# A change to a kernel

A Trainium2 kernel in Tile. Each change is traced through the code before it is run; then its result is given, and at the end why.

## The reference

~~~python
import numpy as np
import jax
import jax.numpy as jnp
def _softmax(x, axis=-1):
    return jax.nn.softmax(x, axis=axis)
def _gelu(x):
    return jax.nn.gelu(x, approximate=True)
def _silu(x):
    return jax.nn.silu(x)
def _sigmoid(x):
    return jax.nn.sigmoid(x)
def _layernorm(x, axis=-1, eps=1e-05):
    m = jnp.mean(x, axis=axis, keepdims=True)
    v = jnp.var(x, axis=axis, keepdims=True)
    return (x - m) / jnp.sqrt(v + eps)
def _scatter_add(tgt, idx, src, axis=0):
    return tgt.at[idx].add(src)
def _segment_sum(src, seg, n):
    return jax.ops.segment_sum(src, seg, n)
kernel_name = 'mk_gnn_preln_d1_gnn_r8_e85c33'
def setup_inputs(seed: int=0):
    np.random.seed(seed)
    _w = jnp.asarray
    def _rec_inputs():
        import jax
        import jax.numpy as jnp
        _gk = jax.random.key(seed)
        x = -6.415e-05 + 1 * jax.random.normal(jax.random.fold_in(_gk, 1), (1250, 1024), jnp.float32)
        src = jax.random.randint(jax.random.fold_in(_gk, 2), (20000,), 0, 1250, jnp.int32)
        dst = jax.random.randint(jax.random.fold_in(_gk, 3), (20000,), 0, 1250, jnp.int32)
        _o = jnp.argsort(dst, stable=True)
        src = src[_o]
        dst = dst[_o]
        edge_type_8 = jax.random.randint(jax.random.fold_in(_gk, 12), (20000,), 0, 8, jnp.int32)
        return (x, src, dst, edge_type_8)
    x, src, dst, edge_type_8 = _rec_inputs()
    def _L0_gnn_setup():
        import jax, jax.numpy as jnp
        import numpy as np
        N, D, R, E = (1250, 1024, 8, 10000)
        def _rgcn(x, edge_index, edge_type, weight, root, bias):
            src, dst = (edge_index[0], edge_index[1])
            msgs = x[src]
            out = x @ root + bias
            n = x.shape[0]
            for r in range(weight.shape[0]):
                mask = (edge_type == r).astype(x.dtype)
                sums = jax.ops.segment_sum(msgs * mask[:, None], dst, num_segments=n)
                cnt = jax.ops.segment_sum(mask, dst, num_segments=n)
                mean = sums / jnp.maximum(cnt, 1.0)[:, None]
                out = out + mean @ weight[r]
            return out
        key = jax.random.key(seed)
        ks = jax.random.split(key, 8)
        s = 1.0 / np.sqrt(D)
        x = jax.random.normal(ks[0], (N, D), dtype=jnp.float32)
        edge_index = jax.random.randint(ks[1], (2, E), 0, N, dtype=jnp.int64)
        edge_type = jax.random.randint(ks[2], (E,), 0, R, dtype=jnp.int64)
        weight = jax.random.normal(ks[3], (R, D, D), dtype=jnp.float32) * s
        root = jax.random.normal(ks[4], (D, D), dtype=jnp.float32) * s
        bias = jnp.zeros((D,), dtype=jnp.float32)
        w_gate = jax.random.normal(ks[5], (2 * D, D), dtype=jnp.float32) * (1.0 / np.sqrt(2 * D))
        b_gate = jnp.zeros((D,), dtype=jnp.float32)
        return {'x': x, 'edge_index': edge_index, 'edge_type': edge_type, 'weight': weight, 'root': root, 'bias': bias, 'w_gate': w_gate, 'b_gate': b_gate}
    _L0_gnn_all = _L0_gnn_setup()
    _L0_gnn_in = {k: v for k, v in _L0_gnn_all.items() if k in ('weight', 'root', 'bias', 'w_gate', 'b_gate')}
    del _L0_gnn_all
    return {'x': x, 'src': src, 'dst': dst, 'edge_type_8': edge_type_8, 'L0_gnn_weight': _L0_gnn_in['weight'], 'L0_gnn_root': _L0_gnn_in['root'], 'L0_gnn_bias': _L0_gnn_in['bias'], 'L0_gnn_w_gate': _L0_gnn_in['w_gate'], 'L0_gnn_b_gate': _L0_gnn_in['b_gate']}
def reference(x, src, dst, edge_type_8, L0_gnn_weight, L0_gnn_root, L0_gnn_bias, L0_gnn_w_gate, L0_gnn_b_gate):
    import jax
    import jax.numpy as jnp
    def _L0_gnn_ref(x, edge_index, edge_type, weight, root, bias, w_gate, b_gate):
        import jax, jax.numpy as jnp
        import numpy as np
        N, D, R, E = (1250, 1024, 8, 10000)
        def _rgcn(x, edge_index, edge_type, weight, root, bias):
            src, dst = (edge_index[0], edge_index[1])
            msgs = x[src]
            out = x @ root + bias
            n = x.shape[0]
            for r in range(weight.shape[0]):
                mask = (edge_type == r).astype(x.dtype)
                sums = jax.ops.segment_sum(msgs * mask[:, None], dst, num_segments=n)
                cnt = jax.ops.segment_sum(mask, dst, num_segments=n)
                mean = sums / jnp.maximum(cnt, 1.0)[:, None]
                out = out + mean @ weight[r]
            return out
        u = _rgcn(x, edge_index, edge_type, weight, root, bias)
        z = jnp.concatenate([u, x], axis=1) @ w_gate + b_gate
        h = jnp.tanh(u) * z + x * (1.0 - z)
        return h
    edge_index = jnp.stack([src, dst])
    h = jnp.maximum(_layernorm(x, axis=-1), 0.0)
    x = x + _L0_gnn_ref(h, edge_index, edge_type_8, L0_gnn_weight, L0_gnn_root, L0_gnn_bias, L0_gnn_w_gate, L0_gnn_b_gate)
    return x
_drawn_inputs = setup_inputs
def setup_inputs(seed=0):
    import zlib
    import numpy as np
    out = dict(_drawn_inputs(seed))
    spreads = {'L0_gnn_bias': (0.0, 0.1), 'L0_gnn_b_gate': (0.0, 0.1)}
    factors = {}
    for name, (base, spread) in spreads.items():
        noise = np.random.default_rng([zlib.crc32(name.encode()), seed]).standard_normal(out[name].shape)
        drawn = base * np.exp(spread * noise) if base else spread * noise
        out[name] = jnp.asarray(drawn.astype(out[name].dtype))
    for name, factor in factors.items():
        out[name] = (out[name] * factor).astype(out[name].dtype)
    return out
~~~

## The kernel

This version passes the check below. Parts that the changes do not touch are left out, as marked.

~~~python
from contextlib import ExitStack
from itertools import zip_longest
import concourse.bass as bass
import concourse.tile as tile
from concourse import mybir
from concourse.masks import make_identity
from concourse._compat import with_exitstack
F32 = mybir.dt.float32
BF16 = mybir.dt.bfloat16
I32 = mybir.dt.int32
I16 = mybir.dt.int16
U16 = mybir.dt.uint16
AF = mybir.ActivationFunctionType
OP = mybir.AluOpType
AX = mybir.AxisListType
EPS = 1e-5
@with_exitstack
def tile_rgcn_highway(
    ctx: ExitStack,
    tc: tile.TileContext,
    x: bass.AP,
    src: bass.AP,
    dst: bass.AP,
    etype: bass.AP,
    weight: bass.AP,
    root: bass.AP,
    bias: bass.AP,
    w_gate: bass.AP,
    b_gate: bass.AP,
    out: bass.AP,
):
    nc = tc.nc
    eng = mybir.EngineType
    ctx.enter_context(tc.manual_schedule(
        engines={eng.PE, eng.DVE, eng.Activation, eng.Pool, eng.SP}))
    P = 128
    N, D = x.shape
    R = weight.shape[0]
    E = src.shape[0]
    KC = D // P
    KQ = KC // 2
    Q = D // 2
    H = Q // 2
    ND = -(-N // P)
    NP = ND // 2
    NCH = -(-E // P)
    EL = E - (P - 1) * NCH
    G = 2
    R0 = (0, 5, R)
    K = ((28, 14, 13, 12, 11, 10, 9, 8, 7, 6), (20, 10, 8, 7, 7, 6, 5, 5, 4, 3))
# ... lines 51 to 59 stand in the diff
    KEYS = ND * P
    NHI = G * ND
    FAR = 1 << 20
    CG = 4
    WIN = 64
    BEFORE = -4000
    GOT = 5
    UB = 4
    LATE = 4
    IDLE = 12
    A11, A12, A22, S1, S2, S3, S4 = range(7)
    A21 = S3
    ORDER = (A11, A12, S2, S3, S1, S4, A22)
    no_wait = mybir.DependencyQuery.ANY_SYNC
    def nrows(d):
        return min(P, N - d * P)
    def block(d):
        return slice(d * P, d * P + nrows(d))
    const = ctx.enter_context(tc.tile_pool(name="const", bufs=1))
    keep = ctx.enter_context(tc.tile_pool(name="keep", bufs=1))
    wpool = ctx.enter_context(tc.tile_pool(name="wpool", bufs=1))
    rows = ctx.enter_context(tc.tile_pool(name="rows", bufs=4))
    dram = ctx.enter_context(tc.tile_pool(name="dram", bufs=1, space=bass.MemoryType.DRAM))
    psum = ctx.enter_context(tc.tile_pool(name="psum", bufs=1, space=bass.MemoryType.PSUM))
    h_dram = dram.tile([N, D], F32, name="h_dram")
    u_dram = [dram.tile([N, D], F32, name=f"u_dram{g}") for g in range(G - 1)]
    hr_dram = dram.tile([N, D], F32, name="hr_dram")
    z_dram = dram.tile([N, D], F32, name="z_dram")
    xh_dram = dram.tile([N, D], F32, name="xh_dram")
    last_dram = dram.tile([N, D], F32, name="last_dram")
    codes_dram = dram.tile([WIN + NCH * P], I16, name="codes_dram")
    y = [dram.tile([(R0[g + 1] - R0[g]) * N, D], F32, name=f"y{g}") for g in range(G)]
    table = dram.tile([G * KEYS * SLOTS, 1], I32, name="table")
    table_more = dram.tile([G * KEYS * MORE, 1], I32, name="table_more")
    edges_dram = dram.tile([3, P, NCH], F32, name="edges_dram")
    lefts_dram = dram.tile([7, P, KQ * Q], F32, name="lefts_dram")
    val_dram = dram.tile([G, KEYS], F32, name="val_dram")
    node_dram = [dram.tile([KEYS, 1], I32, name=f"node_dram{g}") for g in range(G)]
    def bank():
        return psum.tile([P, 512], F32, name="ps", bufs=4)
    def touch(b):
        of = ident.bitcast(BF16)[:, :P]
        nc.tensor.matmul(b.rearrange("p (c k) -> p c k", c=CG), of,
                         of[:, None, :].to_broadcast([P, CG, P]), start=True, stop=True)
    def sum_bank(name="ps_n"):
        return psum.tile([P, CG, P], F32, name=name, bufs=1).rearrange("p c k -> p (c k)")
    def lead():
        return psum.tile([P, 512], F32, name="ps_b", bufs=2)
    wbuf = [wpool.tile([P, KQ, Q], F32, name=f"w{i}") for i in range(9)]
    class Factors:
        def __init__(self, w, old=None):
            self.w, self.old = w, old
        def load(self, i, j, to, queue=None, k=slice(0, KQ)):
            (queue or nc.sync).dma_start(to[:, k], self.w[i * Q + k.start * P:i * Q + k.stop * P,
                                             j * Q:(j + 1) * Q]
                            .rearrange("(k p) n -> p k n", p=P))
            return to
        def load_first(self, k=slice(0, KQ)):
            old = self.old
            if old is None:
                free = wbuf
                self.place = dict(b11=free[0], t3=free[1], b22=free[2], t1=free[3], t2=free[4],
                                  b21=free[5], t4=free[6])
                self.spare = free[7:]
            else:
                self.place = dict(b11=old["a"], t3=old["e"], b22=old["b"], t1=old["d"],
                                  t2=rights, b21=lefts, t4=old["c"])
                self.spare = halves
            p = self.place
            self.of = {A11: p["b11"], A12: p["b21"], S4: p["b22"], S1: p["t1"], S2: p["t2"],
                       S3: p["t3"], A22: p["t4"]}
            self.load(0, 0, p["b11"], k=k)
        def load_next(self):
            self.load(0, 1, self.place["t3"], nc.sync)
        def load_b22(self):
            self.load(1, 1, self.place["b22"])
        def load_b21(self):
            self.load(1, 0, self.place["b21"])
        def make_t1(self, k=slice(0, KQ)):
            p = self.place
            nc.vector.tensor_sub(p["t1"][:, k], p["t3"][:, k], p["b11"][:, k])
        def make_t2(self, k=slice(0, KQ)):
            p = self.place
            nc.vector.tensor_sub(p["t2"][:, k], p["b22"][:, k], p["t1"][:, k])
        def make_t3(self):
            p = self.place
            nc.vector.tensor_sub(p["t3"], p["b22"], p["t3"])
        def make_t4(self):
            p = self.place
            nc.vector.tensor_sub(p["t4"], p["b21"], p["t2"])
    rights, lefts, halves = wbuf[3], wbuf[0], [wbuf[6], wbuf[2]]
    class Matrix:
        def __init__(self, s, old=None):
            self.s, self.of = s, fac[s]
            self.w = dict(a=wbuf[7], b=wbuf[4], c=wbuf[8], d=wbuf[1], e=wbuf[5]) if old is None \
                else dict(old, c=old["e"], e=old["c"])
        def load(self, to):
            i, j = dict(a=(0, 0), b=(0, 1), c=(1, 0), d=(1, 1))[to]
            self.of.load(i, j, self.w[to])
        def factor(self, n):
            return self.w["acaebdc"[n]]
        def make(self, n):
            w = self.w
# ... lines 163 to 169 stand in the diff
        return [b[:, k:k + 2, c:c + H] for k in (0, 2) for c in (0, H)]
    def right(k):
        return rights[:, k].rearrange("p (k n) -> p k n", k=2)
    def left_sum(k):
        return lefts[:, k].rearrange("p (u k f) -> p u k f", u=2, k=2)
    def left_of(n, o, k):
        return h_all[:, 0:4, ORDER[n], k:k + 2].rearrange(
            "p (u o) k f -> p u o (k f)", o=2)[:, :, o]
    def inner_sums(m, n, second):
        b11, b12, b21, b22 = quarters(m.factor(n))
        a11, a12, a21, a22 = [left_of(n, o, k) for o in (0, 1) for k in (0, 2)]
        t1, t2, t3, t4 = [right(k) for k in range(4)]
        s1, s2, s3, s4 = [lefts[:, k].rearrange("p (u f) -> p u f", u=2) for k in range(4)]
        both = slice(2 * second, 2 * second + 2)
        kept = lefts_dram[n].rearrange("p (k n) -> p k n", k=KQ)[:, both]
        from_dram = loaded(m.s, n)
        if from_dram:
            nc.sync.dma_start(lefts[:, both], kept)
        if second:
            nc.vector.tensor_sub(t3, b22, b12)
            nc.vector.tensor_sub(t4, b21, t2)
            if not from_dram:
                nc.vector.tensor_sub(s3, a11, a21)
                nc.vector.tensor_sub(s4, a12, s2)
        else:
            nc.vector.tensor_sub(t1, b12, b11)
            nc.vector.tensor_sub(t2, b22, t1)
            if not from_dram:
                nc.vector.tensor_add(s1, a21, a22)
                nc.vector.tensor_sub(s2, s1, a11)
        if m.s == 1:
            nc.sync.dma_start(kept, lefts[:, both])
    sums_of = {}
    def kind(m, n, between):
        s = m.s
        if n == 0:
            sums_of["lead"] = lead(), lead()
        if "banks" not in sums_of:
            sums_of["banks"] = [bank() for _ in range(4)]
            quarter_rows()
        banks, (la, lb) = sums_of["banks"], sums_of["lead"]
        c11, c12, c21 = sums_of["rows"]
        c22 = c11
        w = m.factor(n)
        b11, b12, b21, b22 = quarters(w)
        chained = regular(s, n)
        def call(k):
            at_call[:] = s, n, k
            old = len(stores)
            if sums_of.get("old"):
                store_rows(sums_of["old"])
                old -= sums_of["old"]
            sums_of["old"] = old
            beside_kind(m, n, k)
            between(k)
        def add(p, a, b, fresh=False, last=True):
            for k in range(a.shape[1]):
                nc.tensor.matmul(p, a[:, k], b[:, k], start=(fresh and k == 0),
                                 stop=(k == a.shape[1] - 1), skip_group_check=True)
        def alone(ks):
            to = lb if n in (1, 4, 5) else la
            fresh = n in (0, 1, 4)
            for k in ks:
                nc.tensor.matmul(to, h_op[NP - 1][:, ORDER[n], k], w[:, k],
                                 start=(fresh and k == 0), stop=(k == KQ - 1),
                                 skip_group_check=True)
        def alone_rows():
            i = NP - 1
            if n == 0:
                nc.scalar.copy(c11[i], la)
            elif n == 1:
                nc.vector.tensor_add(c11[i], c11[i], lb)
                put(s, i, 0, 0, c11[i])
            elif n == 2:
                nc.scalar.copy(c12[i], la)
            elif n == 3:
                nc.scalar.copy(c21[i], la)
            elif n == 4:
                nc.vector.tensor_add(c22[i], c21[i], lb)
                put(s, i, 1, 1, c22[i])
            elif n == 5:
                nc.vector.tensor_add(c12[i], c12[i], lb)
                put(s, i, 0, 1, c12[i])
            else:
                nc.scalar.copy(c21[i], la)
                put(s, i, 1, 0, c21[i])
        def to_rows_of(odd):
            of = [(i, banks[i]) for i in (odd, odd + 2)]
            for i, b in of:
                if n == 0:
                    if not regular(s, 1):
                        nc.scalar.copy(c11[i], b)
                    nc.scalar.copy(c12[i], b)
                elif n == 1:
                    if chained:
                        nc.scalar.copy(c11[i], b)
                    else:
                        nc.vector.tensor_add(c11[i], c11[i], b)
                    put(s, i, 0, 0, c11[i])
                elif n == 2:
                    nc.vector.tensor_add(c12[i], c12[i], b)
                elif n == 3:
                    nc.vector.tensor_add(c21[i], c12[i], b)
                elif n == 4:
                    if not regular(s, 5):
                        nc.vector.tensor_add(c12[i], c12[i], b)
                    nc.vector.tensor_add(c22[i], c21[i], b)
                    put(s, i, 1, 1, c22[i])
                elif n == 5:
                    nc.vector.tensor_add(c12[i], c12[i], b)
                    put(s, i, 0, 1, c12[i])
                else:
                    nc.vector.tensor_add(c21[i], c21[i], b)
                    put(s, i, 1, 0, c21[i])
        def next_sums():
            if n < 6:
                if not regular(s, n + 1):
                    inner_sums(m, n + 1, 0)
            elif s < LAST:
                inner_sums(matrix_of(s + 1), 0, 0)
        if chained:
            alone(range(KQ))
            alone_rows()
            call(0)
            m.make(n)
            for j, i in enumerate((0, 2, 1, 3)):
                add(banks[i], h_op[i][:, ORDER[n]], w, fresh=n == 6)
                if i == 2:
                    to_rows_of(0)
                if i == 0:
                    next_sums()
                call(j + 1)
            to_rows_of(1)
            return
        x = sum_bank("ps_n")
        xs = [x[:, :H], x[:, H:]]
        for u in range(2):
            add(xs[u], h_op[2 * u][:, ORDER[n], 0:2], b11, fresh=u == 0)
        if s == 1 and n == 0:
            for b in banks:
                touch(b)
        for u in range(2):
            nc.scalar.copy(banks[2 * u][:, :H], xs[u])
        inner_sums(m, n, 1)
        y = sum_bank("ps_q")
        for u in range(2):
            add(y[:, u * H:(u + 1) * H], left_sum(0)[:, u], right(0), fresh=u == 0)
        ys = ys_room[n % 2]
        nc.scalar.copy(ys, y)
        call(0)
        for u in range(2):
            add(xs[u], left_sum(1)[:, u], right(1))
        for u in range(2):
            add(banks[2 * u][:, :H], h_op[2 * u][:, ORDER[n], 2:4], b21)
        for u in range(2):
            nc.vector.tensor_add(banks[2 * u][:, H:], xs[u], ys[:, u * H:(u + 1) * H])
        call(1)
        alone(range(KQ))
        alone_rows()
        m.make(n)
        call(2)
        for u in range(2):
            add(xs[u], left_sum(2)[:, u], right(2))
        for u in range(2):
            nc.scalar.copy(banks[2 * u + 1].rearrange("p (a n) -> p a n", a=2),
                           xs[u][:, None, :].to_broadcast([P, 2, H]))
        next_sums()
        call(3)
        for u in range(2):
            add(banks[2 * u][:, H:], left_sum(3)[:, u], b22)
        to_rows_of(0)
        call(4)
        for u in range(2):
            add(banks[2 * u + 1][:, :H], h_op[2 * u + 1][:, ORDER[n], 2:4], right(3))
        for u in range(2):
            b = banks[2 * u + 1][:, H:]
            nc.vector.tensor_add(b, b, ys[:, u * H:(u + 1) * H])
        to_rows_of(1)
    def quarter_rows():
        t = [rows.tile([P, D], F32, name="row") for _ in range(4)]
        q = [r[:, c:c + Q] for r in t for c in (0, Q)] + [b[:, k] for b in halves
                                                          for k in range(KQ)]
        sums_of["rows"] = q[:NP], q[NP:2 * NP], q[2 * NP:3 * NP]
# ... lines 353 to 357 left out
    stores = []
    def store_rows(n=None):
        for _ in range(len(stores) if n is None else n):
            nc.sync.dma_start(*stores.pop(0))
    def put(s, i, part, half, t):
# ... lines 363 to 366 left out
        else:
            g = max(k for k in range(G) if R0[k] <= s)
            to, o = y[g], (s - R0[g]) * N + d * P
        if half is None:
            nc.sync.dma_start(to[o:o + n, :], t[:n])
        else:
            stores.append((to[o:o + n, half * Q:(half + 1) * Q], t[:n]))
    def beside_kind(m, n, k):
        s = m.s
        if k != 0 and s < LAST:
            return
        if s < LAST:
            to = {3: "a", 4: "c", 5: "b", 6: "d"}.get(n)
# ... lines 380 to 383 left out
        if (n, k) == (3, 0):
            gate.old = m.w
# ... lines 386 to 435 left out
    def product(aop, w, to, between=lambda j: None, last=None, pieces=1, second=None, third=None,
# ... lines 437 to 440 left out
        def add(b, i, fresh=False, at=slice(0, Q), ks=range(KQ)):
            for k in ks:
                nc.tensor.matmul(b[:, at], aop[:, i, k, :], w.of[i][:, k, at],
                                 start=(fresh and k == 0), stop=(k == KQ - 1),
                                 skip_group_check=True)
# ... lines 446 to 525 left out
    def step(s, i, between=lambda j: None, second=None):
# ... lines 527 to 530 left out
        def beside(j):
            at_call[:] = 0, i, j
            m = matrix_of(1)
            to = {(2, 3): "a", (3, 3): "c", (NP - 1, 2): "b", (NP - 1, 3): "d"}.get((i, j))
# ... lines 535 to 539 left out
        product(h_op[i], fac[s], t, between=beside, second=second, lone=i == NP - 1)
# ... lines 541 to 565 left out
    h_op = [h_all[:, i] for i in range(NP)]
    def rows_of(to, of, at, op=OP.bypass):
# ... lines 568 to 579 left out
    def slot_weights(g, at, w, t, drc):
        n = at.shape[2]
        for r in range(R0[g], R0[g + 1]):
            by, to = rcp[:, :, r], w
            if r > R0[g]:
                by, to = drc, t
                nc.vector.tensor_sub(drc, rcp[:, :, r], rcp[:, :, r - 1])
            nc.vector.scalar_tensor_tensor(to, at, float((r - R0[g]) * N),
                                           by[:, :, None].to_broadcast([P, ND, n]),
                                           op0=OP.is_ge, op1=OP.mult)
            if r > R0[g]:
                nc.vector.tensor_add(w, w, t)
                yield
        nc.vector.scalar_tensor_tensor(w, at, float(FAR), w, op0=OP.is_lt, op1=OP.mult)
    def slot_counts(g, at, t, cum, to):
        n = R0[g + 1] - R0[g]
# ... lines 596 to 600 left out
        nc.vector.tensor_sub(to[:, :, R0[g]:R0[g + 1]], cum[:, :, :n], cum[:, :, 1:n + 1])
# ... lines 602 to 614 left out
        yield
        nc.gpsimd.dma_start(node[:, g, :], node_dram[g].rearrange("(d p) o -> p (d o)", p=P))
        yield
        yield
        nc.gpsimd.tensor_single_scalar(node_key[:, g, :], node[:, g, :], g * KEYS, op=OP.add)
        for d in range(ND):
            rows_of(idx[:, g, d, :], table_rows, node_key[:, g, d:d + 1])
            if d % 2:
                yield
    def sliding(t, o, m):
        of = t[:, o:o + NCH]
        return bass.AP(of.tensor, of.offset, [of.ap[0], (1, m), of.ap[1]])
    def ranks(codes, own, to, same, more, add=False):
        m = same.shape[1]
        own = own[:, None, :].to_broadcast([P, m, NCH])
        for o in range(0, WIN, m):
            nc.vector.tensor_tensor(more if o else same, sliding(codes, o, m), own,
                                    op=OP.is_equal)
            if o:
                nc.vector.tensor_add(same, same, more)
            yield
        while m > 2:
            m //= 2
            nc.vector.tensor_add(same[:, :m], same[:, :m], same[:, m:2 * m])
        if add:
            nc.vector.tensor_add(to, to, same[:, 0])
            nc.vector.tensor_add(to, to, same[:, 1])
        else:
            nc.vector.tensor_add(to, same[:, 0], same[:, 1])
        yield
    def out_of_order(codes, a, b):
        nc.vector.tensor_sub(a, codes[:, WIN:], codes[:, WIN - 1:WIN + NCH - 1])
        nc.vector.tensor_sub(b, codes[:, WIN:], codes[:, :NCH])
        nc.vector.scalar_tensor_tensor(a, a, 3.0, b, op0=OP.add, op1=OP.min)
        nc.vector.tensor_reduce(most[:, 2:3], a, axis=AX.X, op=OP.min)
        nc.vector.tensor_single_scalar(most[:, 2:3], most[:, 2:3], 1.5, op=OP.is_lt)
    def places_of(key, rank, to, t):
        nc.vector.scalar_tensor_tensor(t, key, float(SLOTS), rank, op0=OP.mult, op1=OP.add)
        nc.vector.tensor_scalar(to, rank, float(SLOTS), float(FAR), op0=OP.is_ge, op1=OP.mult)
        nc.vector.tensor_add(to, to, t)
    def to_table(row_col, at_i, c):
        ins = nc.gpsimd.indirect_dma_start(
            out=table[:, :],
            out_offset=bass.IndirectOffsetOnAxis(ap=at_i[:, c:c + 1], axis=0),
            in_=row_col[:, c:c + 1], in_offset=None,
            bounds_check=G * KEYS * SLOTS - 1, oob_is_err=False)
        tc.declare_no_dep(ins.ins, query=no_wait, group="scatter", reason="each edge has its own slot")
        tc.add_to_no_dep_group("scatter", ins.ins)
        nc.gpsimd.memset(apart, 0.0)
    def of_nodes(in_table, is_edge, runs, val, ids_f):
        nc.vector.tensor_single_scalar(is_edge, in_table, float(FAR), op=OP.is_lt)
        nc.vector.reduce_sum(runs, is_edge, axis=AX.X)
# ... lines 667 to 673 stand in the diff
                                       op0=OP.is_gt, op1=OP.mult, accum_out=to)
    room_all = keep.tile([P, 4 * H + 4 * P], F32, name="inner")
    ys_room = [room_all[:, k * Q:(k + 1) * Q] for k in range(2)]
    with ExitStack() as early:
        ix1 = early.enter_context(tc.tile_pool(name="ix1", bufs=1))
        xpool = early.enter_context(tc.tile_pool(name="xpool", bufs=3))
        first_part = early.enter_context(ExitStack())
        def load_x(i, part, t=None, pieces=1):
            d = i + part * NP
            n = nrows(d)
            if t is None:
                t = xpool.tile([P, D], F32, name="xt")
            for j in range(pieces):
                at = slice(j * D // pieces, (j + 1) * D // pieces)
                (nc.scalar if j else nc.sync).dma_start(t[:n, at], x[d * P:d * P + n, at])
            return t
        def scratch(i, part):
            return h_op[i][:, 2 * part:2 * part + 2].rearrange("p a k f -> p (a k f)")
        class Normed:
            def __init__(self, d, xt, ht):
                self.d, self.n, self.xt, self.ht = d, nrows(d), xt, ht
                self.st = xpool.tile([P, 2, 6], F32, name="st")
                self.mv, self.sd, self.rs, self.less = [
                    xpool.tile([P, w], F32, name=name)
                    for name, w in (("mv", 2), ("sd", 1), ("rs", 1), ("less", 1))]
            def stats(self, j):
                n = self.n
                nc.vector.bn_stats(self.st[:n, j, :], self.xt[:n, j * Q:(j + 1) * Q])
            def spread(self):
                n = self.n
                nc.vector.bn_aggr(self.mv[:n], self.st[:n].rearrange("p a b -> p (a b)"))
                nc.scalar.activation(self.sd[:n], self.mv[:n, 1:2], AF.Sqrt, bias=eps[:n])
            def scale(self):
                n = self.n
                nc.vector.reciprocal(self.rs[:n], self.sd[:n])
                nc.vector.scalar_tensor_tensor(self.less[:n], self.mv[:n, 0:1], -1.0, self.rs[:n],
                                               op0=OP.mult, op1=OP.mult)
            def centre(self, parts):
                n = self.n
                nc.vector.reciprocal(self.rs[:n], self.sd[:n])
                for j in range(parts):
                    at = slice(j * D // parts, (j + 1) * D // parts)
                    nc.vector.tensor_scalar(self.ht[:n, at], self.xt[:n, at], self.mv[:n, 0:1],
                                            self.rs[:n], op0=OP.subtract, op1=OP.mult)
            def relu(self, parts=1):
                n = self.n
                for j in range(parts):
                    at = slice(j * D // parts, (j + 1) * D // parts)
                    nc.scalar.activation(self.ht[:n, at], self.xt[:n, at], AF.Relu,
                                         scale=self.rs[:n], bias=self.less[:n])
            def store(self):
                at = slice(self.d * P, self.d * P + self.n)
# ... lines 726 to 741 left out
        def factored(i, blocks):
            for part in range(2):
                transposed(h_op[i], part, blocks[part].ht, blocks[part].n)
# ... lines 745 to 754 left out
        x2 = [load_x(2, 0, h_op[2][:, S1:S2 + 1].rearrange("p a k f -> p (a k f)")), load_x(2, 1)]
# ... lines 756 to 776 left out
        transposed(h_op[0], 0, b0[0].ht, b0[0].n, True)
# ... lines 778 to 780 left out
        def second_block():
            transposed(h_op[0], 1, b0[1].ht, b0[1].n)
            fac[0].make_t1(slice(0, 2))
            left(h_op[0], (0,))
            fac[0].make_t1(slice(2, KQ))
            left(h_op[0], (1,))
            fac[0].make_t2(slice(0, 2))
            fac[0].make_t2(slice(2, KQ))
            left(h_op[0], (2, 3))
# ... lines 790 to 801 left out
        def columns():
# ... lines 803 to 805 left out
            nc.vector.tensor_single_scalar(late, ed["typ"], float(R0[1]), op=OP.is_ge)
            for g in range(2, G):
                nc.vector.scalar_tensor_tensor(late, ed["typ"], float(R0[g]), late,
                                               op0=OP.is_ge, op1=OP.add)
            nc.gpsimd.memset(codes[:, :WIN], BEFORE)
            nc.vector.scalar_tensor_tensor(codes[:, WIN:], ed["dst"], 4.0, late,
                                           op0=OP.mult, op1=OP.add)
            nc.sync.dma_start(codes_dram[None, :WIN], codes[:1, :WIN])
            nc.sync.dma_start(codes_dram[WIN:].rearrange("(p c) -> p c", c=NCH), codes[:, WIN:])
            nc.sync.dma_start(codes[:, :WIN],
                              codes_dram[:P * NCH].rearrange("(p c) -> p c", c=NCH)[:, :WIN])
            yield
            nc.vector.scalar_tensor_tensor(key_col, late, float(KEYS), ed["dst"],
                                           op0=OP.mult, op1=OP.add)
            row = ix0.tile([P, NCH], F32, name="row")
            nc.vector.scalar_tensor_tensor(row, ed["typ"], float(N), ed["src"],
                                           op0=OP.mult, op1=OP.add)
            for g in range(1, G):
                nc.vector.tensor_scalar(late, ed["typ"], float(R0[g]),
                                        float((R0[g - 1] - R0[g]) * N),
                                        op0=OP.is_ge, op1=OP.mult)
                nc.vector.tensor_add(row_col if g == G - 1 else row, row, late)
            nc.gpsimd.iota(ids, pattern=[[P, ND]], base=0, channel_multiplier=1)
            nc.vector.tensor_copy(ids_f, ids)
            yield
            yield
            same, more = [ix0.tile([P, WIN // 4, NCH], BF16, name=name) for name in ("same", "more")]
            yield from ranks(codes, codes[:, WIN:], rank, same, more)
            out_of_order(codes, late, row)
            yield
            yield
            yield
            nc.vector.reduce_max(most[:, 0:1], rank, axis=AX.X)
            nc.vector.scalar_tensor_tensor(row, most[:, 2:3].to_broadcast([P, NCH]), float(SLOTS),
                                           rank, op0=OP.mult, op1=OP.add)
            places_of(key_col, row, at_i, late)
            yield
        def scatters():
            for c in range(NCH):
                to_table(row_col, at_i, c)
                if c % 2:
                    yield
            for k, t in enumerate((key_col, row_col.bitcast(F32), rank)):
                nc.sync.dma_start(edges_dram[k], t)
            yield
        def order():
            with tc.tile_pool(name="sort", bufs=1) as sp:
                val = sp.tile([P, NHI], F32, name="val")
                pos = sp.tile([P, NHI], F32, name="pos")
                one = sp.tile([P, 1], F32, name="one")
                nc.vector.memset(one, 1.0)
                in_table = sp.tile([P, NHI, SLOTS], I32, name="in_table")
                nc.gpsimd.dma_start(in_table, table.rearrange("(b p s) o -> p b (s o)", p=P, s=SLOTS))
                for _ in range(14):
# ... lines 860 to 866 stand in the diff
                    yield
                junk = sp.tile([P, KEYS], BF16, name="junk")
                for g in range(G):
                    for d in range(ND):
                        c = g * ND + d
                        larger(v_bc[:, g, :], val[:, c:c + 1], one, junk, pos[:, c:c + 1])
                        yield
                    nc.vector.tensor_copy(pos_i[:, g, :], pos[:, g * ND:(g + 1) * ND])
                    for _ in rows_and_weights(g):
                        pass
                for _ in range(3):
                    yield
        HEAVY = True
        def turn(i, blocks, second, *of):
            def flat(t):
                return t.rearrange("p a k f -> p (a k f)")
            to, of = (room_all[:, :D], flat(second)), [flat(t) for t in of]
            for part in range(2):
                b = blocks[part]
                in_halves(b.ht, b.n, of[part])
                turned(of[part], to[part])
                yield
            for part in range(2):
                whole_again(h_op[i], part, to[part], blocks[part].n)
                yield
        def norms():
            for _ in range(3):
                yield
            both(*b1)
            b1[1].relu()
            fac[0].make_t4()
            for b in b1:
                b.store()
            yield
            yield
            factored(1, b1)
            left(h_op[1])
            yield
            for b in b0:
                b.with_x()
            yield
            x3 = [load_x(3, part) for part in range(2)]
            b2 = [Normed(2 + part * NP, x2[part], scratch(NP - 1, part)) for part in range(2)]
            both(*b2)
            for b in b1:
                b.with_x()
            yield
            b2[1].relu()
            turn_of = turn(2, b2, h_op[3][:, 0:2], h_op[3][:, S2:S3 + 1], h_op[4][:, S2:S3 + 1])
            next(turn_of)
            for b in b2:
                b.store()
# ... lines 919 to 929 left out
            left(h_op[2])
# ... lines 931 to 935 left out
            turn_of = turn(3, b3, h_op[3][:, S1:S2 + 1], h_op[4][:, S2:S3 + 1], h_op[3][:, 0:2])
# ... lines 937 to 950 left out
            left(h_op[3])
            yield
            b4 = [None, None]
            turn_of = turn(4, b4, h_op[4][:, S1:S2 + 1], h_op[4][:, 0:2], h_op[4][:, S3:S4 + 1])
            for part in range(2):
                ht = xpool.tile([P, D], F32, name="xt") if part else \
                    h_op[4][:, S3:S4 + 1].rearrange("p a k f -> p (a k f)")
# ... lines 958 to 974 left out
            left(h_op[4])
# ... lines 976 to 995 left out
    with ExitStack() as edges_part:
# ... lines 997 to 1000 left out
        fresh = [GOT]
        def got():
            t = gpool.tile([P, D], F32, name="got")
            if fresh[0]:
                nc.gpsimd.memset(t, 0.0)
                fresh[0] -= 1
# ... lines 1007 to 1038 left out
        def edges(g, blocks, to, late=0, more={}):
# ... lines 1040 to 1045 left out
            for t in range(-1, leaves[-1] + 4):
# ... lines 1047 to 1053 left out
                if then.get(t):
# ... lines 1055 to 1066 left out
        def spread(e, total, of):
            share = [0 if s == LAST and n > ENDS else SHARE[n] for s, n in of]
            parts, said = CALLS * sum(share), [0, 0]
            def between(k):
                s, n, _ = at_call
                said[0] += 0 if s == LAST and n > ENDS else SHARE[n]
# ... lines 1073 to 1217 left out
        def order_again():
# ... lines 1219 to 1229 left out
            v_bc, junk = got()[:, :KEYS // 2], got().bitcast(BF16)
            for g in range(G):
                for half in range(2):
                    at = slice(half * KEYS // 2, (half + 1) * KEYS // 2)
                    nc.gpsimd.dma_start(v_bc, val_dram[g:g + 1, at].to_broadcast([P, KEYS // 2]))
                    for c in range(g * ND, (g + 1) * ND):
                        to = pos[:, c:c + 1]
                        larger(v_bc, val[:, c:c + 1], one, junk, part if half else to)
                        if half:
                            nc.vector.tensor_add(to, to, part)
                nc.vector.tensor_copy(pos_i[:, g, :], pos[:, g * ND:(g + 1) * ND])
                for _ in rows_and_weights(g):
                    pass
        def counts_over():
            def load(of):
                return nc.values_load(
                    of[0:1, 0:1], min_val=0, max_val=E // MORE,
                    skip_runtime_bounds_check_because="no more passes than edges")
            with tc.If(load(n_any) > 0):
                with tc.If(load(n_far) > 0):
                    far_ranks()
                    order_again()
                    for g in range(G):
                        for _ in counts(g):
                            pass
                    passes_over()
                over = load(n_over)
                with tc.If(over > 0):
                    p = Passes()
                    with tc.For_i(0, over, 1):
                        p.to_table()
                        for g in range(G):
                            slot_rows(g, more_rows, p.at)
                            for _ in slot_counts(g, p.at, p.t, p.cum, p.more):
                                pass
                        nc.vector.tensor_add(rcp, rcp, p.more)
                        p.next()
        ready = beside_group()
        def on(j):
            next(ready, None)
        while s < R0[1]:
            step(s, i, on)
            s, i = next(steps)
            if (s, i) == (R0[1] - 1, 6):
                for _ in ready:
                    pass
                counts_over()
                ready = weights_of_groups()
        def with_ready(e):
            for _ in e:
                next(ready, None)
                yield
        first_group = with_ready(edges(0, range(ND), u_back(0), LATE))
        next(first_group)
        s, i = beside(first_group, sum(K[0]) + LATE + 1, s, i, R0[2] - 1)
        passes = nc.values_load(n_pass[0:1, 0:1], min_val=0, max_val=E // MORE,
                                skip_runtime_bounds_check_because="no more passes than edges")
        with tc.If(passes > 0):
            def further(g, d, ks, at, w):
                n = nrows(d)
                u = upool.tile([P, D], F32, name="u")
                rows_of(u[:n], u_dram[-1][:, :], node[:n, g, d:d + 1])
                for k in ks:
                    add_slot(u, g, d, k, at, w)
                nc.gpsimd.indirect_dma_start(
                    out=u_dram[-1][:, :],
                    out_offset=bass.IndirectOffsetOnAxis(ap=node[:n, g, d:d + 1], axis=0),
                    in_=u[:n], in_offset=None)
            for g in range(G):
                for d in range(ND):
                    if K[g][d] < SLOTS:
                        further(g, d, range(K[g][d], SLOTS), idx[:, g], w_of[:, g])
            p = Passes()
            with tc.For_i(0, passes, 1):
                p.to_table()
                for g in range(G):
                    slot_rows(g, more_rows, p.at)
                    for _ in slot_weights(g, p.at, p.w, p.t, drc):
                        pass
                    for d in range(ND):
                        further(g, d, range(MORE), p.at, p.w)
                p.next()
        LG = G - 1
        HELD = 4
        def to_last(d, u):
            n = nrows(d)
            nc.sync.dma_start(last_dram[d * P:d * P + n, :], u[:n])
        def add_hr(d, u):
            n = nrows(d)
            t = got()
            rows_of(t[:n], hr_dram[:, :], node[:n, LG, d:d + 1])
            us[d] = u
            return lambda: nc.vector.tensor_add(u[:n], u[:n], t[:n])
        def place_of(what, i, part):
            o = ("z", "d").index(what)
            if i % 2:
                w = fac[NM - 1].spare[o].rearrange("p k n -> p (k n)")
                return w[:, part * D:(part + 1) * D]
            return h_op[2 * o + part][:, :2].rearrange("p a k f -> p (a k f)")
        def pair(i):
            return [(part, 2 * i + part, nrows(2 * i + part)) for part in range(2)]
        hs, xhs, adds, outs = {}, {}, [], []
        def scatter_outs():
            while outs:
                d, t = outs.pop(0)
                n = nrows(d)
                to_rows(out, t[:n], node[:n, LG, d:d + 1], "out")
        PIECES = ((2, Q), (4, H), (4, 0))
        piece_at = small.tile([P, len(PIECES)], I32, name="piece_at")
        for k, (m, o) in enumerate(PIECES):
# ... lines 1340 to 1372 left out
        u_op = [Lefts([h_op[NP - 1][:, k] for k in (A11, A12)] + [a[:, S2] for a in h_op]),
                Lefts([a[:, S3] for a in h_op] + [a[:, S1] for a in h_op[:2]])]
# ... lines 1375 to 1418 left out
        between = spread(last, LATE + sum(K[LG]) + GOT + 4, kinds(s, i, LAST))
# ... lines 1420 to 1422 left out
        while s < NM - 1:
            def beside_h(k):
                between(k)
                if s == LAST and (i, k) in hooks:
# ... lines 1427 to 1429 left out
        store_rows()
# ... lines 1431 to 1506 left out
~~~

## The check

Each version is built for the chip and then run in the instruction-level simulator with its race detector on. The run must end, and the outputs must be finite and agree with the reference within bounds. A version can fail by a data race, a semaphore race, a deadlock, NaN or inf, wrong values, a read of memory that it has not written, or a refusal by the build. The simulator fills memory that was never written with NaN and refuses most reads of bytes that still belong to an earlier tile. Tile gives a tile its slot at its first write; tiles of one tag take their slots in the order in which the code first writes them, while other ready work may be reordered; a deadlock over slots is found when the kernel is built.

## Change 1, to the kernel above

~~~diff
--- before.py
+++ after.py
@@ -51,9 +51,9 @@
     INDEXED = 3
     LAST = R + 1
     CALLS = 5
-    REGULAR = (1, 5)
-    LOADED = (0, 2, 3, 4, 6)
-    SHARE = (8, 14, 8, 10, 8, 14, 10)
+    REGULAR = ((1, 5), (1, 2, 3, 5))
+    LOADED = (3,)
+    SHARE = (9, 11, 9, 11, 9, 11, 10)
     ENDS = 5
     SLOTS = max(max(k) for k in K)
     MORE = 4
@@ -163,7 +163,7 @@
             for to, a, b in {0: ("edb", "bba"), 1: ("adb",), 2: ("cca",)}.get(n, ()):
                 nc.vector.tensor_sub(w[to], w[a], w[b])
     def regular(s, n):
-        return s >= R0[1] and n in REGULAR or (s, n) == (LAST, 6)
+        return s >= R0[1] and n in REGULAR[s >= R0[2]] or (s, n) == (LAST, 6)
     def loaded(s, n):
         return 1 < s < R0[1] or s >= R0[1] and n in LOADED
     def quarters(b):
@@ -667,7 +667,7 @@
         nc.vector.tensor_single_scalar(val, runs, 2048.0, op=OP.mult)
         val3 = val.rearrange("p (g d) -> p g d", g=G)
         nc.vector.tensor_sub(val3, val3, ids_f[:, None, :].to_broadcast([P, G, ND]))
-        nc.sync.dma_start(val_dram.rearrange("g (p d) -> p g d", p=P), val3)
+        nc.gpsimd.dma_start(val_dram.rearrange("g (p d) -> p g d", p=P), val3)
     def larger(of, val, one, junk, to):
         n = of.shape[-1]
         nc.vector.scalar_tensor_tensor(junk[:, :n], of, val, one.to_broadcast([P, n]),
@@ -860,7 +860,7 @@
                     yield
                 of_nodes(in_table, sp.tile([P, NHI, SLOTS], F32, name="is_edge"), runs, val, ids_f)
                 v_bc = sp.tile([P, G, KEYS], F32, name="v_bc")
-                nc.sync.dma_start(v_bc.rearrange("p g k -> p (g k)"),
+                nc.gpsimd.dma_start(v_bc.rearrange("p g k -> p (g k)"),
                                   val_dram.rearrange("(o g) k -> o (g k)", o=1)
                                   .to_broadcast([P, G * KEYS]))
                 for _ in range(4):
~~~

### Trace

1. The diff, hunk by hunk.
   - `REGULAR` becomes a pair, `LOADED` shrinks to `(3,)`, `SHARE` takes new weights. These steer `kind`, `inner_sums` and `spread`, so they reach `lefts`, `lefts_dram` and the four `ps` banks.
   - `regular` indexes `REGULAR` by `s >= R0[2]`.
   - The `val_dram` store in `of_nodes` moves from the sync queue to the gpsimd queue.
   - The `v_bc` load in `order` makes the same move.

2. The index. `R0 = (0, 5, R)` with R = 8, so a bool picks the tuple: s = 5, 6, 7 give `(1, 5)`, and s = 8, 9 give `(1, 2, 3, 5)`. `LAST = R + 1` is 9, and `(LAST, 6)` stays regular. No index leaves the pair.

3. `LOADED`. Is anything now read from `lefts` unwritten? For s >= 5 and n = 0, 2, 4, 6, `from_dram` is False. The first half writes `s1` and `s2` from `h_all`, and the second writes `s3` and `s4 = a12 - s2`. `s2` is `lefts[:, 1]`, which nothing printed between the halves of one kind rewrites. The same formulas filled `kept` at s = 1, so the values match the loaded ones. For n = 3 at s = 5..7 the rows of `lefts_dram[3]` were stored at s = 1, when no kind was regular. This closes on the two `if not from_dram:` branches.

4. WAR on `lefts`. `next_sums()` stands after `add(xs[u], left_sum(1)[:, u], right(1))`, so slots 0 and 1 are already read; slots 2 and 3 wait for the next kind's second call. Tile derives the waits from those accesses.

5. The DMA moves. Both sides are F32, so there is no cast, and the memories are SBUF and DRAM, which gpsimd may serve. Does the read overtake the write on one queue? The Trainium skill's DMA page says the same queue does not order them; only the completion semaphore does. Both name `val_dram`, an ordinary tile with no `declare_no_dep`, so a RAW wait is generated. The store needs DVE's `val3`, which needs `in_table`, loaded by gpsimd earlier: no cycle appears.

6. `SHARE`. The old sum is 72, the new one 70. `parts` is computed from the same tuple as `said`, so the ratio is self-consistent. A chained kind makes `call(0)` and `call(1..4)`, five in all, equal to `CALLS`. The pacing lines in `spread` are left out.

7. The banks across kinds, s = 7 first. Kind 0 is unchained: `nc.scalar.copy(banks[2 * u][:, :H], xs[u])` and its fellows replace the bank, leaving P0. Kind 1 is chained: `add(banks[i], ..., fresh=n == 6)` has start False, and the bank bits stay set, so it holds P0+P1. `c11` copies that, which is right. Kind 2 is unchained, so the bank is replaced by P2 and `c12 = P0 + P2`. Kind 4 leaves P4, chained kind 5 gives P4+P5, and `if not regular(s, 5)` avoids counting P4 twice. So chaining always carries in the preceding bank.

8. Now s = 8. Kind 1 leaves P0+P1. Kind 2 is regular: does anything reset the bank? `fresh` is False for n = 2, no copy into the banks stands in the chained branch, and in `kind` `touch` runs only at s = 1, n = 0. The PSUM page of the Trainium skill states that a matmul without `first_mm` adds where the bit is set. The bank becomes P0+P1+P2.

9. The consumer: `elif n == 2: nc.vector.tensor_add(c12[i], c12[i], b)` has no chained case. `c12` held P0 from kind 0, so it becomes 2·P0+P1+P2 instead of P0+P2. Kind 3 adds P3 to the same bank, and `tensor_add(c21[i], c12[i], b)` gives 3·P0+2·P1+2·P2+P3 instead of P0+P2+P3.

10. Does a later kind cancel it? Kind 4 is unchained and resets the bank, but `c22 = c21 + b`, `c12 += b` at kind 5 and `c21 += b` at kind 6 build on the spoilt rows. `put` sends three quadrants off wrong; only c11 survives.

11. The lone block differs: `alone` puts n = 1 in `lb` and n = 2, 3 in `la`, so `la` is P0+P2, then P0+P2+P3. Those rows stay correct, which confirms the intended sums. Blocks 0 to 3 of the pairs are spoilt at s = 8 and again at s = 9.

12. Weighing. s = 8 and 9 are beyond the relation weights and feed the dense terms of the result. P0 and P1 are full-size products, so the excess is of the order of the terms themselves, finite and the same on every schedule. No race, hang or build refusal was found before it. The forecast is wrong values.

Verdict before the run: it gives wrong values (chance of passing: 4 in 100).

### Result

The version gave wrong values.

~~~text
output 0 (1250, 1024): relative error 7.101e-01 (under 2e-2 is asked for); farthest at (1009, 462): -27.641807556152344 for -1.2587230205535889
~~~

## Trying a fix

Steps 8 and 9 found this: the stale bank behind relative error 7.101e-01 and -27.64 for -1.26 at (1009, 462). A repair must start the bank afresh in chained kinds 2 and 3, because `to_rows_of` adds each product to rows already holding the earlier sums.

~~~diff
--- before.py
+++ after.py
@@ -294,5 +294,5 @@
             m.make(n)
             for j, i in enumerate((0, 2, 1, 3)):
-                add(banks[i], h_op[i][:, ORDER[n]], w, fresh=n == 6)
+                add(banks[i], h_op[i][:, ORDER[n]], w, fresh=n in (2, 3, 6))
                 if i == 2:
                     to_rows_of(0)
~~~

With `start` at k = 0, kind 2 leaves P2 and kind 3 leaves P3, so `c12` is P0+P2 and `c21` is P0+P2+P3. Kinds 1 and 5 still carry their bank. The first matmul writes all 512 columns, so the bits are set again for kind 4, which accumulates onto copied data. No tile or space is added. What remains is a fault in the left-out pacing lines or the moved DMAs, which the wrong values could have hidden. Chance of passing: 88 in 100.

The patched version passed the check.

The pass confirms that starting the banks afresh in kinds 2 and 3 cures the fault; the patched version was not run on a chip. Both kinds stay regular and no hunk of the change is given up. The second fault that the forecast allowed for in the pacing or the moved DMAs did not show. No run tested those hunks alone, so neither is proven by itself.

## Why change 1 failed

The PSUM page of the Trainium skill gives the deciding rule: a matmul without `first_mm` adds where the written bit is set. Before the change, kinds 2 and 3 were unchained, and engine copies and adds replaced the bank's contents before it was read. The chained branch has only `fresh` for that. A chip would give wrong values too (not run): the page says that the chip does not guard these rules, and that a group whose first matmul lacks `first_mm` accumulates onto what an earlier matmul left where the bit is set.

The trace in hindsight. The trace's forecast was right. Step 8 decided it; steps 9 and 10 carry it to three of the four output quarters, and their coefficients recount correctly.

Step 3 reaches too far with "for s >= 5 and n = 0, 2, 4, 6" where it goes on to say that the first half writes `s1` and `s2`: at `s` = 8 and 9 kind 2 is regular, as is kind 6 at `s` = 9, so `inner_sums` is not called for them. The finding is untouched. Step 7's "chaining always carries in the preceding bank" is also too wide: kind 6 at `s` = 9 is chained but starts afresh through `fresh=n == 6`. In the failing version it holds for kinds 1, 2, 3 and 5, which is all that step 8 needs; in the patched version it holds for kinds 1 and 5.

Step 12's "dense terms of the result" rests on left-out lines about what `s` = 8 and 9 multiply. The gpsimd moves of step 5 remain in the patched version, which passes.

To carry over. When more steps are switched onto an accumulating branch, check for each new step whether its PSUM bank should start afresh or carry on, and what its consumer expects the bank to hold.
